# A change to a kernel

A Trainium2 kernel in raw Bass. Each change is traced through the code before it is run; then its result is given, and at the end why.

## The kernel

This version passes the check below. Parts that the changes do not touch are left out, as marked.

~~~python
from contextlib import ExitStack
import concourse.bass as bass
from concourse import mybir
F32 = mybir.dt.float32
F16 = mybir.dt.float16
BF16 = mybir.dt.bfloat16
I32 = mybir.dt.int32
U8 = mybir.dt.uint8
ACT = mybir.ActivationFunctionType
ALU = mybir.AluOpType
AX = mybir.AxisListType
HEADS = 16
EPS = 1e-5
NEWTON = 3
RSQRT_SEED = float(0x5F3759DF)
LN_PARTS = 5 + 3 * NEWTON
class Group:
    def __init__(self, half, parity):
        self.half, self.parity = half, parity
    def after(self, k):
        s = self.parity + k
        return Group(self.half + s // 2, s % 2)
    @property
    def n(self):
        return self.half * 2 + self.parity
    def batch(self, b):
        return self.half * 4 + (2 * self.parity + b)
def bass_gated_cross_attention_ternary_ffn(
    nc: bass.Bass, x, ctx_in, mask, g_xattn, g_ffn, wq, wk, wv, wo, w1, b1, w2, b2, out
):
    B, S, D = x.shape
    C = ctx_in.shape[2]
    FF = w1.shape[0]
    P = 128
    HD = D // HEADS
    KD = D // P
    C1 = C - P
    T = 2 * S
    NG = B // 2
    UH = 4
    UNITS = HEADS // UH
    VC = 2 * HD + 1
    FB = FF // P
    QB = 4
    NQ = B // QB
    SCALE = float(HD) ** -0.5
    HR = 3 * HD
    SR = HR + 2
    RB = 64
    RK = 34
    MOVES = 4
    MAX_UNIT = 64.0
    LAG = 2
    HBUF = 4
    assert S == P and D == KD * P and 0 < C1 <= P and UH * S == 512 and B % 8 == 0 and FB % HBUF == 0
    x_v = x.rearrange("b s d -> s b d")
    out_v = out.rearrange("b s d -> s b d")
    ctx_v = ctx_in.rearrange("b s c -> s b c")
    with ExitStack() as top:
        def sem(name):
            return top.enter_context(nc.semaphore(name))
        def sb(name, shape, dt, where=top):
            return where.enter_context(nc.sbuf_tensor(name, shape, dt))
        xres = sb("xres", [P, B, D], F32)
        ident = sb("ident", [P, P], F32)
        ident16 = sb("ident16", [P, P], F16)
        ones = sb("ones", [P, P], F32)
        gates = sb("gates", [P, 4], F32)
        stats = sb("stats", [P, QB, 6], F32)
        meanvar = sb("meanvar", [P, QB, 2], F32)
        rstd = sb("rstd", [P, 3, QB], F32)
        norm = sb("norm", [P, 2, QB], F32)
        wstat = sb("wstat", [P, 8], F32)
        gate_x, gate_f = gates[:, 2:3], gates[:, 3:4]
        one = ExitStack()
        q_rows, k_rows = [None] * 2, [None] * 2
        for p in range(2):
            q_rows[p] = sb(f"q_rows{p}", [P, 2, HEADS, S], F16, one)
            k_rows[p] = sb(f"k_rows{p}", [P, 2, HEADS, S], F16, one)
        wq_sb = sb("wq_sb", [P, KD, D], F32, one)
        wk_sb = sb("wk_sb", [P, 2, D], F32, one)
        wv_sb = sb("wv_sb", [P, 2, D], F32, one)
        wo_sb = sb("wo_sb", [P, KD, D], F32, one)
        vmask = sb("vmask", [P, B], F32, one)
        escale = sb("escale", [P, B], F32, one)
        masks = [sb(f"masks{p}", [P, 4], F32, one) for p in range(2)]
        ctx_sb = [sb(f"ctx_sb{p}", [P, 2, C], F32, one) for p in range(2)]
        xln = sb("xln", [P, 2, D], F32, one)
        xlnT = sb("xlnT", [P, KD, T], F32, one)
        ctxT = [sb(f"ctxT{p}", [P, 2, T], F32, one) for p in range(2)]
        q16 = [sb(f"q16_{p}", [P, 2, 2, KD, S], F16, one) for p in range(2)]
        k16 = sb("k16", [P, 2, 2, KD, S], F16, one)
        v16 = [sb(f"v16_{p}", [P, 2, HEADS, VC], F16, one) for p in range(2)]
        prob = [sb(f"prob{p}", [P, UH * S], F32, one) for p in range(UNITS)]
        probl = [sb(f"probl{p}", [P, UH * S], F16, one) for p in range(UNITS)]
        wq_raw = prob[0][:].rearrange("p (k n) -> p k n", k=KD)
        wk_raw = prob[1][:].rearrange("p (k n) -> p k n", k=2)
        smax = sb("smax", [P, 2, HEADS], F32, one)
        smax16 = sb("smax16", [P, 2, 2 * HEADS], F16, one)
        smaxT = [sb(f"smaxT{p}", [2 * HEADS, S], F16, one) for p in range(2)]
        rsum = sb("rsum", [P, 2, HEADS], F32, one)
        attn = [sb(f"attn{p}", [P, HEADS, HD], F32, one) for p in range(2)]
        attnT = sb("attnT", [P, KD, S], F32, one)
        maskT = attnT[:, 0, :]
        one.close()
        two = ExitStack()
        w1_raw = sb("w1_raw", [P, FB, D], F32, two)
        w2_raw = sb("w2_raw", [P, KD, FF], F32, two)
        w_neg = sb("w_neg", [P, FB * D], F16, two)
        w1_t = sb("w1_t", [P, FB, D], F16, two)
        w2_t = sb("w2_t", [P, KD, FF], F16, two)
        w1T = sb("w1T", [P, KD, FF], F16, two)
        w2T = sb("w2T", [P, FB, D], F16, two)
        b1_sb = sb("b1_sb", [P, FB], F32, two)
        b2_sb = sb("b2_sb", [P, D], F32, two)
        b2g = sb("b2g", [P, D], F32, two)
        yln = sb("yln", [P, QB, D], F32, two)
        y16 = [sb(f"y16_{p}", [P, 2, KD, QB * S], F16, two) for p in range(2)]
        hid = [sb(f"hid{p}", [P, QB * S], F32, two) for p in range(HBUF)]
        hidl = [sb(f"hidl{p}", [P, QB * S], F16, two) for p in range(HBUF)]
        ystage = [sb(f"ystage{p}", [P, QB, D], F32, two) for p in range(2)]
        two.close()
        bank = [top.enter_context(nc.psum_tensor(f"bank{i}", [P, 512], F32)) for i in range(8)]
        tr_bank, pj_bank = bank[0], bank[1]
        sm_bank, st_bank, pv_bank = bank[2:4], bank[4:6], bank[6:8]
        yt_bank, h_bank = bank[0:2], bank[2:4]
        y_bank = [bank[4:6], bank[6:8]]
        consts_set, k_rows_set = sem("consts_set"), sem("k_rows_set")
        weights_in = sem("weights_in")
        patterns_set = sem("patterns_set")
        mask_in = sem("mask_in")
        mask_f32 = sem("mask_f32")
        mask_transposed = sem("mask_transposed")
        mask_copied = sem("mask_copied")
        mask_counted = sem("mask_counted")
        mask_set = sem("mask_set")
        masks_picked, v_masked = sem("masks_picked"), sem("v_masked")
        gates_in = sem("gates_in")
        gates_set = sem("gates_set")
        x_in = sem("x_in")
        ctx_loaded = [sem(f"ctx_loaded{p}") for p in range(2)]
        ln_step = sem("ln_step")
        ln_ready, ln_done = sem("ln_ready"), sem("ln_done")
        x_transposed, xT_copied = sem("x_transposed"), sem("xT_copied")
        ctx_transposed, ctxT_copied = sem("ctx_transposed"), sem("ctxT_copied")
        q_made, q_high, q_split = sem("q_made"), sem("q_high"), sem("q_split")
        k_made, k_high, k_split = sem("k_made"), sem("k_high"), sem("k_split")
        v_made, v_high, v_split = sem("v_made"), sem("v_high"), sem("v_split")
        q_moved = [sem(f"q_moved{b}") for b in range(2)]
        k_moved = [sem(f"k_moved{b}") for b in range(2)]
        weights_permuted = sem("weights_permuted")
        rough_scored, max_taken = sem("rough_scored"), sem("max_taken")
        max_rounded, max_split = sem("max_rounded"), sem("max_split")
        max_transposed, maxT_copied = sem("max_transposed"), sem("maxT_copied")
        max_moved = [sem(f"max_moved{b}") for b in range(2)]
        scored, exp_done, prob_split = sem("scored"), sem("exp_done"), sem("prob_split")
        weighed, norm_read, norm_done = sem("weighed"), sem("norm_read"), sem("norm_done")
        attn_transposed, attnT_copied = sem("attn_transposed"), sem("attnT_copied")
        projected, x1_done = sem("projected"), sem("x1_done")
        ffn_in, b1_in, ffn_b2_in = sem("ffn_in"), sem("b1_in"), sem("ffn_b2_in")
        w_step, w_summed, w_ternary = sem("w_step"), sem("w_summed"), sem("w_ternary")
        w_transposed, wT_copied = sem("w_transposed"), sem("wT_copied")
        b2_scaled = sem("b2_scaled")
        y_step, y_ready, y_done = sem("y_step"), sem("y_ready"), sem("y_done")
        y_transposed, y_high, y_split = sem("y_transposed"), sem("y_high"), sem("y_split")
        biased = sem("biased")
        h_made, gelu_done, h_split = sem("h_made"), sem("gelu_done"), sem("h_split")
        h_used, y_added = sem("h_used"), sem("y_added")
        y_out = [sem(f"y_out{p}") for p in range(2)]
        NC_SETS = 3
        def move_parts(sp, g, b, parts, src, dst, moved):
            for r, part in zip((0, HD, 2 * HD, RB), parts):
                sp.dma_start(dst[g.parity][r:r + HD, b], src[:, part, b]).then_inc(moved[b], 16)
        def move_heads(sp, g, b, split, free):
            if free is not None:
                sp.wait_ge(scored, free)
            sp.wait_ge(q_split, split)
            move_parts(sp, g, b, (0, 1, 0, 0), q16[g.parity], q_rows, q_moved)
            sp.wait_ge(k_split, split)
            move_parts(sp, g, b, (0, 0, 1, 0), k16, k_rows, k_moved)
        def move_max(sp, g, b, copied):
            sp.wait_ge(maxT_copied, copied)
            sp.dma_start(q_rows[g.parity][HR:SR, b], smaxT[b][:]).then_inc(max_moved[b], 16)
        def load_x(sp, half):
            sp.dma_start(xres[:, bass.ds(half * QB, QB), :], x_v[:, bass.ds(half * QB, QB), :]).then_inc(x_in, 16)
        def load_ctx(sp, g):
            sp.dma_start(ctx_sb[g.parity][:], ctx_v[:, bass.ds(g.batch(0), 2), :]).then_inc(
                ctx_loaded[g.parity], 16)
        def sp_group(sp, g, left):
            first = isinstance(g.half, int) and g.n == 0
            def held(value):
                return value if isinstance(value, int) else sp.snap(value)
            split1, split2 = held(g.n + 2), held(g.n + 3)
            scored_before = None if first else held(2 * UNITS * g.n)
            scored_b0 = held((g.n + 3) * (2 * UNITS) - 5 * UNITS)
            max_b1, max_b0 = held(g.batch(1) + 1), held(g.batch(0) + 3)
            x_past = held(g.half + 3) if g.parity == 1 else None
            if g.parity == 1 and left >= 6:
                sp.wait_ge(ln_ready, x_past)
                load_x(sp, g.half + 3)
            if left >= 3:
# ... lines 202 to 210 left out
        def transpose_x(pe, g, tr_free):
            for busy in tr_free:
                pe.wait_ge(*busy)
            pe.wait_ge(ln_done, 2 * (g.n + 1))
            for k in range(KD):
                for b in range(2):
                    last = pe.transpose(tr_bank[:, k * T + b * S:k * T + (b + 1) * S],
                                        xln[:, b, k * P:(k + 1) * P], ident[:])
            last.then_inc(x_transposed, 1)
            return [(xT_copied, g.n + 1)]
        def transpose_ctx(pe, g, tr_free):
            for busy in tr_free:
                pe.wait_ge(*busy)
            pe.wait_ge(ctx_loaded[g.parity], 16 * (g.half + 1))
            for b in range(2):
                pe.transpose(tr_bank[:, b * S:(b + 1) * S], ctx_sb[g.parity][:, b, 0:P], ident[:])
            for b in range(2):
                last = pe.transpose(tr_bank[0:C1, T + b * S:T + (b + 1) * S],
                                    ctx_sb[g.parity][:, b, P:C], ident[:])
            last.then_inc(ctx_transposed, 1)
            return [(ctxT_copied, g.n + 1)]
        def project_q(pe, g, m):
            if m == 0:
                pe.wait_ge(xT_copied, g.n + 1)
            for k in range(KD):
                last = pe.matmul(pj_bank[:, m * T:(m + 1) * T], wq_sb[:, k, m * P:(m + 1) * P],
                                 xlnT[:, k, :], start=(k == 0), stop=(k == KD - 1))
            if m == KD - 1:
                last.then_inc(q_made, 1)
        def project_k(pe, g, m):
            if m == 0:
                pe.wait_ge(ctxT_copied, g.n + 1)
            for k, rows in enumerate((P, C1)):
                last = pe.matmul(pj_bank[:, m * T:(m + 1) * T], wk_sb[0:rows, k, m * P:(m + 1) * P],
                                 ctxT[g.parity][0:rows, k, :], start=(k == 0), stop=(k == 1))
            if m == KD - 1:
                last.then_inc(k_made, 1)
        def project_v(pe, g, b):
            for k, rows in enumerate((P, C1)):
                last = pe.matmul(pj_bank[:, b * D:(b + 1) * D], ctxT[g.parity][0:rows, k, b * S:(b + 1) * S],
                                 wv_sb[0:rows, k, :], start=(k == 0), stop=(k == 1))
            if b == 1:
                last.then_inc(v_made, 1)
        def rough_free(pe, g, b, u):
            n = g.batch(b) * UNITS + u
            if not (isinstance(n, int) and n < 2):
                pe.wait_ge(max_taken, n - 1)
            if u == 0:
                pe.wait_ge(k_moved[b], 16 * MOVES * (g.n + 1))
                pe.wait_ge(q_moved[b], 16 * MOVES * (g.n + 1))
        def rough_head(pe, g, b, u, c):
            return pe.matmul(sm_bank[u % 2][:, c * S:(c + 1) * S], q_rows[g.parity][RB:RB + RK, b, u * UH + c, :],
                             k_rows[g.parity][RB:RB + RK, b, u * UH + c, :], start=True, stop=True)
        def rough_scores(pe, g, b, u):
            rough_free(pe, g, b, u)
            for c in range(UH):
                last = rough_head(pe, g, b, u, c)
            last.then_inc(rough_scored, 1)
        def transpose_max(pe, g, b, tr_free):
            for busy in tr_free:
                pe.wait_ge(*busy)
            n = g.batch(b)
            pe.wait_ge(max_split, n + 1)
            pe.transpose(tr_bank[0:2 * HEADS, 0:S // 2].bitcast(F16), smax16[:, b, :],
                         ident16[:]).then_inc(max_transposed, 1)
            return [(maxT_copied, n + 1)]
        def scores(pe, g, b, u, rough=None):
            n = g.batch(b) * UNITS + u
            if rough is not None:
                rough_free(pe, *rough)
            if u == 0:
# ... lines 282 to 284 left out
            for c in range(UH):
                if rough is not None:
                    made = rough_head(pe, *rough, c)
                    if c == UH - 1:
# ... lines 289 to 293 left out
        def weigh(pe, g, b, u):
            n = g.batch(b)
            half, c0 = u // 2, u % 2 * UH
            pe.wait_ge(prob_split, n * UNITS + (u + 1))
            if b == 0 and u == 0:
                pe.wait_ge(v_masked, g.n + 1)
# ... lines 300 to 309 left out
        def transpose_attn(pe, n, b, tr_free):
            for busy in tr_free:
                pe.wait_ge(*busy)
            pe.wait_ge(norm_done, 2 * n + 2)
            for k in range(KD):
                last = pe.transpose(tr_bank[:, k * S:(k + 1) * S],
                                    attn[b][:].rearrange("p h d -> p (h d)")[:, k * P:(k + 1) * P], ident[:])
            last.then_inc(attn_transposed, 1)
            return [(attnT_copied, n + 1)]
        def project_out(pe, n, tr_free):
            for busy in tr_free:
                pe.wait_ge(*busy)
            pe.wait_ge(attnT_copied, n + 1)
            for k in range(KD):
                last = pe.matmul(tr_bank[:, 0:D], attnT[:, k, :], wo_sb[:, k, :], start=(k == 0),
                                 stop=(k == KD - 1))
            last.then_inc(projected, 1)
            return [(x1_done, n + 1)]
        def pe_first(pe):
            pe.wait_ge(consts_set, NC_SETS)
# ... lines 330 to 333 left out
            g0, g1 = Group(0, 0), Group(0, 1)
            pe.wait_ge(ln_done, 2)
            tr = transpose_x(pe, g0, [])
            pe.wait_ge(weights_in, 16 * 6)
# ... lines 338 to 356 left out
            project_k(pe, g1, 0)
            for u in range(2, UNITS):
                rough_scores(pe, g0, 0, u)
            project_k(pe, g1, 1)
# ... lines 361 to 363 left out
        def pe_group(pe, g, left):
            first = isinstance(g.half, int) and g.n == 0
            before, g1, g2 = g.after(-1), g.after(1), g.after(2)
            tr = [(maxT_copied, 1)] if first else []
            scores(pe, g, 0, 0, (g, 1, 2))
            if not first:
# ... lines 370 to 374 left out
            if left >= 2:
# ... lines 376 to 378 left out
                project_q(pe, g2, 1)
            scores(pe, g, 0, 2, (g1, 0, 0) if left >= 1 else None)
            weigh(pe, g, 0, 0)
            tr = transpose_max(pe, g, 1, tr)
            scores(pe, g, 0, 3, (g1, 0, 1) if left >= 1 else None)
            weigh(pe, g, 0, 1)
            if not first:
                tr = transpose_attn(pe, g.batch(0) - 1, 1, tr)
            if left >= 2:
                pe.wait_ge(q_split, g.n + 3)
                project_k(pe, g2, 0)
                project_k(pe, g2, 1)
            scores(pe, g, 1, 0, (g1, 0, 2) if left >= 1 else None)
            weigh(pe, g, 0, 2)
            if not first:
                tr = project_out(pe, g.batch(0) - 1, tr)
            scores(pe, g, 1, 1, (g1, 0, 3) if left >= 1 else None)
            weigh(pe, g, 0, 3)
            if left >= 3:
                tr = transpose_x(pe, g.after(3), tr)
            scores(pe, g, 1, 2, (g1, 1, 0) if left >= 1 else None)
            weigh(pe, g, 1, 0)
            if left >= 1:
                tr = transpose_max(pe, g1, 0, tr)
                if left >= 2:
                    pe.wait_ge(k_split, g.n + 3)
                else:
                    pe.wait_ge(v_split, g.n + 1)
                project_v(pe, g1, 0)
            scores(pe, g, 1, 3, (g1, 1, 1) if left >= 1 else None)
            weigh(pe, g, 1, 1)
            tr = transpose_attn(pe, g.batch(0), 0, tr)
            if left >= 1:
                project_v(pe, g1, 1)
            if left == 0:
                tr = project_out(pe, g.batch(0), tr)
                for u in range(2, UNITS):
                    weigh(pe, g, 1, u)
                tr = transpose_attn(pe, g.batch(1), 1, tr)
                project_out(pe, g.batch(1), tr)
        def apply_x(act, g):
            act.wait_ge(ln_ready, g.half + 1)
            if not (isinstance(g.half, int) and g.n == 0):
                act.wait_ge(x_transposed, g.n)
            for b in range(2):
                r = 2 * g.parity + b
                act.activation(xln[:, b, :], row_of(g.batch(b)), ACT.Identity, bias=norm[:, 1, r:r + 1],
                               scale=norm[:, 0, r:r + 1]).then_inc(ln_done, 1)
        def copy_xT(act, g):
            act.wait_ge(x_transposed, g.n + 1)
            if not (isinstance(g.half, int) and g.n == 0):
                act.wait_ge(q_made, g.n)
            act.copy(xlnT[:].rearrange("p k t -> p (k t)"), tr_bank[:]).then_inc(xT_copied, 1)
        def copy_ctxT(act, g):
            act.wait_ge(ctx_transposed, g.n + 1)
            if not (isinstance(g.half, int) and g.n < 2):
                act.wait_ge(v_made, g.n - 1)
            act.copy(ctxT[g.parity][:, 0, :], tr_bank[:, 0:T])
            act.copy(ctxT[g.parity][0:C1, 1, :], tr_bank[0:C1, T:2 * T]).then_inc(ctxT_copied, 1)
        def by_batch(psum):
            return psum[:].rearrange("p (m b s) -> p b m s", m=KD, b=2)
        def high_q(act, g):
            act.wait_ge(q_made, g.n + 1)
            if not (isinstance(g.half, int) and g.n < 2):
                for b in range(2):
                    act.wait_ge(q_moved[b], 16 * MOVES * (g.n - 1))
            act.copy(q16[g.parity][:, 0], by_batch(pj_bank)).then_inc(q_high, 1)
        def high_k(act, g):
            act.wait_ge(k_made, g.n + 1)
            if not (isinstance(g.half, int) and g.n == 0):
                for b in range(2):
                    act.wait_ge(k_moved[b], 16 * MOVES * g.n)
            act.copy(k16[:, 0], by_batch(pj_bank)).then_inc(k_high, 1)
        def high_v(act, g):
            act.wait_ge(v_made, g.n + 1)
            if not (isinstance(g.half, int) and g.n < 2):
                act.wait_ge(weighed, 2 * UNITS * (g.n - 1))
            act.wait_ge(masks_picked, g.n + 1)
            for b in range(2):
                last = act.activation(v16[g.parity][:, b, :, 0:HD],
                                      pj_bank[:, b * D:(b + 1) * D].rearrange("p (h d) -> p h d", h=HEADS),
                                      ACT.Identity, bias=0.0, scale=masks[g.parity][:, b:b + 1])
            last.then_inc(v_high, 1)
        def copy_maxT(act, g, b):
            n = g.batch(b)
            act.wait_ge(max_transposed, n + 1)
            if not (isinstance(g.half, int) and g.n == 0):
                act.wait_ge(max_moved[b], 16 * g.n)
            act.copy(smaxT[b][:],
                     tr_bank[0:2 * HEADS, 0:S // 2].bitcast(F16)).then_inc(maxT_copied, 1)
        def exponentials(act, g, b, u):
            n = g.batch(b) * UNITS + u
            act.wait_ge(scored, n + 1)
            if not (isinstance(n, int) and n < UNITS):
                act.wait_ge(weighed, n - (UNITS - 1))
            act.activation(prob[u][:], st_bank[u % 2][:], ACT.Exp, bias=0.0,
                           scale=masks[g.parity][:, 2 + b:3 + b]).then_inc(exp_done, 1)
        def copy_attnT(act, n):
            act.wait_ge(attn_transposed, n + 1)
            if not (isinstance(n, int) and n == 0):
                act.wait_ge(projected, n)
            act.copy(attnT[:].rearrange("p k t -> p (k t)"), tr_bank[:, 0:KD * S]).then_inc(attnT_copied, 1)
# ... lines 481 to 528 left out
        def ln_part(dve, i, rows, step, base, ready):
            half, y, t = (rstd[:, k, :] for k in range(3))
            if i > 0:
                dve.wait_ge(step, base + i)
            if i == 0:
                for b, row in enumerate(rows):
                    last = dve.bn_stats(stats[:, b, :], row)
            elif i == 1:
                dve.tensor_copy(t, stats[:, :, 1])
                for b in range(QB):
                    last = dve.bn_aggr(meanvar[:, b, :], stats[:, b, :])
            elif i == 2:
                dve.tensor_scalar(half, meanvar[:, :, 1], EPS, -0.5, ALU.add, ALU.mult)
                last = dve.tensor_scalar(t, meanvar[:, :, 1], EPS, None, ALU.add)
            elif i == 3:
                last = dve.tensor_scalar(y.bitcast(I32), t.bitcast(I32), -0.5, RSQRT_SEED, ALU.mult, ALU.add)
            elif i == LN_PARTS - 1:
                dve.scalar_tensor_tensor(norm[:, 1, :], meanvar[:, :, 0], -1.0, norm[:, 0, :], ALU.mult,
                                         ALU.mult).then_inc(ready, 1)
                return
            elif i % 3 == 1:
                last = dve.tensor_tensor(t, y, y, ALU.mult)
            elif i % 3 == 2:
                last = dve.tensor_tensor(t, t, half, ALU.mult)
            else:
                last = dve.scalar_tensor_tensor(norm[:, 0, :] if i == LN_PARTS - 2 else y, t, 1.5, y, ALU.add,
                                                ALU.mult)
            last.then_inc(step, 1)
        def row_of(batch):
            return xres[:, bass.ds(batch, 1), :].rearrange("p o d -> p (o d)")
        def norm_x(dve, half, parts):
            for i in parts:
                if i == 0:
                    dve.wait_ge(x_in, 16 * (half + 1))
                if i == LN_PARTS - 2 and not (isinstance(half, int) and half == 0):
                    dve.wait_ge(ln_done, QB * half)
                rows = [row_of(half * QB + b) for b in range(QB)] if i == 0 else ()
                ln_part(dve, i, rows, ln_step, half * (LN_PARTS - 1), ln_ready)
        def low_q(dve, g):
            dve.wait_ge(q_high, g.n + 1)
            for b in range(2):
                last = dve.tensor_tensor(q16[g.parity][:, 1, b], by_batch(pj_bank)[:, b], q16[g.parity][:, 0, b],
                                         ALU.subtract)
            last.then_inc(q_split, 1)
        def low_k(dve, g):
            dve.wait_ge(k_high, g.n + 1)
            for b in range(2):
                last = dve.tensor_tensor(k16[:, 1, b], by_batch(pj_bank)[:, b], k16[:, 0, b], ALU.subtract)
            last.then_inc(k_split, 1)
        def pick_masks(pool, g):
            if not (isinstance(g.half, int) and g.n < 2):
                pool.wait_ge(weighed, 2 * UNITS * (g.n - 1))
            for c, source in ((0, vmask), (2, escale)):
                last = pool.tensor_tensor(masks[g.parity][:, c:c + 2], source[:, bass.ds(g.batch(0), 2)],
                                          ones[:, 0:2], ALU.mult)
            last.then_inc(masks_picked, 1)
            pool.wait_ge(masks_picked, g.n + 1)
            for b in range(2):
                last = pool.tensor_tensor(v16[g.parity][:, b, :, 2 * HD], ones[:, 0:HEADS],
                                          masks[g.parity][:, b:b + 1].to_broadcast([P, HEADS]), ALU.mult)
            last.then_inc(v_masked, 1)
        def low_v(dve, g):
            dve.wait_ge(v_high, g.n + 1)
            for b in range(2):
                last = dve.scalar_tensor_tensor(
                    v16[g.parity][:, b, :, HD:2 * HD],
                    pj_bank[:, b * D:(b + 1) * D].rearrange("p (h d) -> p h d", h=HEADS),
                    masks[g.parity][:, b:b + 1], v16[g.parity][:, b, :, 0:HD], ALU.mult, ALU.subtract)
            last.then_inc(v_split, 1)
        def take_max(dve, g, b, u):
            n = g.batch(b) * UNITS + u
            dve.wait_ge(rough_scored, n + 1)
            dve.tensor_reduce(smax[:, b, u * UH:(u + 1) * UH],
                              sm_bank[u % 2][:].rearrange("p (h j) -> p h j", h=UH), AX.X,
                              ALU.max).then_inc(max_taken, 1)
        def round_max(dve, g, b):
            n = g.batch(b)
            dve.wait_ge(max_taken, (n + 1) * UNITS)
            dve.tensor_scalar(smax16[:, b, 0:HEADS], smax[:, b, :], 1.0 / MAX_UNIT, None,
                              ALU.mult).then_inc(max_rounded, 1)
        def low_max(dve, g, b):
            n = g.batch(b)
            dve.wait_ge(max_rounded, n + 1)
            dve.scalar_tensor_tensor(smax16[:, b, HEADS:2 * HEADS], smax[:, b, :], 1.0 / MAX_UNIT,
                                     smax16[:, b, 0:HEADS], ALU.mult, ALU.subtract).then_inc(max_split, 1)
        HB = HEADS // 2
        def read_weighed(dve, n, b, half):
            heads = slice(half * HB, (half + 1) * HB)
            dve.wait_ge(weighed, n * UNITS + 2 * (half + 1))
            if not (isinstance(n, int) and n < 2):
                dve.wait_ge(attn_transposed, n - 1)
            pv = pv_bank[half][:, 0:HB * VC].rearrange("p (h c) -> p h c", h=HB)
            dve.reciprocal(rsum[:, b, heads], pv[:, :, 2 * HD])
            dve.tensor_reduce(attn[b][:, heads, :],
                              pv[:, :, 0:2 * HD].rearrange("p h (two d) -> p h d two", two=2), AX.X,
                              ALU.add).then_inc(norm_read, 1)
        def normalise(dve, n, b, half):
            heads = slice(half * HB, (half + 1) * HB)
            dve.wait_ge(norm_read, n * 2 + (half + 1))
            dve.tensor_tensor(attn[b][:, heads, :], attn[b][:, heads, :],
                              rsum[:, b, heads].unsqueeze(2).to_broadcast([P, HB, HD]),
                              ALU.mult).then_inc(norm_done, 1)
        def add_attention(dve, n):
            dve.wait_ge(projected, n + 1)
            row = xres[:, bass.ds(n, 1), :].rearrange("p o d -> p (o d)")
            dve.scalar_tensor_tensor(row, tr_bank[:, 0:D], gate_x, row, ALU.mult, ALU.add).then_inc(x1_done, 1)
        def dve_first(dve):
            dve.memset(ones[:], 1.0).then_inc(consts_set, 1)
            dve.wait_ge(mask_in, 16)
            dve.tensor_copy(maskT, escale[:].bitcast(U8)[:, 0:B]).then_inc(mask_f32, 1)
            g0, g1 = Group(0, 0), Group(0, 1)
            norm_x(dve, 0, range(LN_PARTS))
            dve.wait_ge(mask_transposed, 1)
            dve.tensor_copy(vmask[:], st_bank[0][:, 0:B]).then_inc(mask_copied, 1)
            dve.wait_ge(weights_in, 16 * 6)
            for raw, w in ((wq_raw, wq_sb), (wk_raw, wk_sb)):
                for k in range(2):
                    rows = C1 if raw is wk_raw and k == 1 else P
                    for m in range(KD):
                        last = dve.tensor_copy(
                            w[0:rows, k, m * P:(m + 1) * P].rearrange("p (d j) -> p d j", d=HD),
                            raw[0:rows, k, :].rearrange("p (j m d) -> p m d j", m=KD, d=HD)[:, m])
                    last.then_inc(weights_permuted, 1)
            dve.wait_ge(mask_counted, 1)
            dve.tensor_scalar(maskT, st_bank[1][:, 0:B], 0.5, None, ALU.is_lt)
            dve.tensor_scalar(escale[:], st_bank[1][:, 0:B], 0.5, SCALE, ALU.is_gt, ALU.mult).then_inc(mask_f32, 1)
            dve.wait_ge(mask_f32, 2)
            dve.tensor_tensor(vmask[:], vmask[:], maskT, ALU.max).then_inc(mask_set, 1)
            dve.wait_ge(mask_set, 1)
            low_q(dve, g0)
            dve.wait_ge(gates_set, 1)
            low_k(dve, g0)
            norm_x(dve, 1, range(0, LN_PARTS - 2))
            low_v(dve, g0)
            norm_x(dve, 1, range(LN_PARTS - 2, LN_PARTS))
            low_q(dve, g1)
            for u in range(UNITS):
                take_max(dve, g0, 0, u)
            round_max(dve, g0, 0)
            low_max(dve, g0, 0)
            low_k(dve, g1)
            for u in range(2):
                take_max(dve, g0, 1, u)
        def dve_group(dve, g, left):
            first = isinstance(g.half, int) and g.n == 0
            g1, g2 = g.after(1), g.after(2)
            def norm(i):
                if left == 0:
                    norm_y(dve, Group(0, 0), (i,))
                if g.parity == 0 and left >= 4:
                    norm_x(dve, g.half + 2, (i,))
            norm(0)
            take_max(dve, g, 1, 2)
            if not first:
                add_attention(dve, g.batch(0) - 2)
            norm(1)
            take_max(dve, g, 1, 3)
            round_max(dve, g, 1)
            norm(2)
            low_max(dve, g, 1)
            norm(3)
            if not first:
                read_weighed(dve, g.batch(0) - 1, 1, 1)
                normalise(dve, g.batch(0) - 1, 1, 1)
            if left >= 2:
                low_q(dve, g2)
            norm(4)
            if left >= 1:
                take_max(dve, g1, 0, 0)
            norm(5)
            if left >= 1:
                take_max(dve, g1, 0, 1)
            norm(6)
            read_weighed(dve, g.batch(0), 0, 0)
            norm(7)
            normalise(dve, g.batch(0), 0, 0)
            if left >= 1:
                take_max(dve, g1, 0, 2)
            if left >= 2:
                low_k(dve, g2)
            norm(8)
            if not first:
                add_attention(dve, g.batch(0) - 1)
            norm(9)
            if left >= 1:
                take_max(dve, g1, 0, 3)
                round_max(dve, g1, 0)
                low_max(dve, g1, 0)
            norm(10)
            read_weighed(dve, g.batch(0), 0, 1)
            norm(11)
            normalise(dve, g.batch(0), 0, 1)
            if left >= 1:
                take_max(dve, g1, 1, 0)
            norm(12)
            if left >= 1:
                take_max(dve, g1, 1, 1)
            norm(13)
            read_weighed(dve, g.batch(1), 1, 0)
            normalise(dve, g.batch(1), 1, 0)
            if left >= 1:
                low_v(dve, g1)
            if left == 0:
                sum_weights(dve, 0)
                add_attention(dve, g.batch(0))
                read_weighed(dve, g.batch(1), 1, 1)
                normalise(dve, g.batch(1), 1, 1)
                sum_weights(dve, 1)
                add_attention(dve, g.batch(1))
        def low_prob(pool, g, b, u):
            n = g.batch(b) * UNITS + u
            pool.wait_ge(exp_done, n + 1)
            pool.tensor_tensor(probl[u][:], prob[u][:], prob[u][:].bitcast(BF16)[:, 1::2],
                               ALU.subtract).then_inc(prob_split, 1)
        def pool_group(pool, g, left):
            for b in range(2):
                for u in range(UNITS):
                    low_prob(pool, g, b, u)
                    if b == 1 and u == 0 and left >= 1:
                        pick_masks(pool, g.after(1))
        def over_pairs(engine, do, pairs, apart=1):
            for s in range(2):
                do(engine, Group(0, s), 2 * pairs - 1 - s)
            with engine.Fori(1, pairs - apart) as i:
                for s in range(2):
                    do(engine, Group(i, s), 2 * apart + 1 - s)
            for r in range(pairs - apart, pairs):
                for s in range(2):
                    do(engine, Group(r, s), 2 * (pairs - r) - 1 - s)
        def over_groups(engine, do, apart=1):
            over_pairs(engine, do, NG // 2, apart)
        def steps(engine, do):
            over_pairs(engine, do, NQ // 2)
        def sum_weights(dve, i):
            dve.wait_ge(ffn_in, 16 * 2)
            dve.tensor_reduce(wstat[:, i:i + 1], (w1_raw, w2_raw)[i][:].rearrange("p a b -> p (a b)"), AX.X,
                              ALU.add, apply_absolute_value=True).then_inc(w_step, 1)
        def thresholds(dve):
            dve.wait_ge(w_summed, 1)
            dve.tensor_scalar(wstat[:, 2:4], h_bank[0][:, 0:2], 0.5 / float(FF * D), 0.5e-8, ALU.mult,
                              ALU.max).then_inc(w_step, 1)
            dve.wait_ge(w_step, 3)
            dve.tensor_scalar(wstat[:, 4:6], wstat[:, 2:4], -1.0, None, ALU.mult).then_inc(w_step, 1)
            dve.wait_ge(w_step, 4)
        def make_ternary(dve, i):
            raw, tern = ((w1_raw, w1_t), (w2_raw, w2_t))[i]
            flat = raw[:].rearrange("p a b -> p (a b)")
            if i:
                dve.wait_ge(w_ternary, i)
            dve.tensor_scalar(w_neg[:], flat, wstat[:, 4 + i:5 + i], None, ALU.is_lt).then_inc(w_step, 1)
            dve.wait_ge(w_step, 5 + i)
            dve.scalar_tensor_tensor(tern[:].rearrange("p a b -> p (a b)"), flat, wstat[:, 2 + i:3 + i],
                                     w_neg[:], ALU.is_gt, ALU.subtract).then_inc(w_ternary, 1)
        def scale_b2(dve):
            dve.wait_ge(ffn_b2_in, 16)
            dve.tensor_scalar(b2g[:], b2_sb[:], gate_f, None, ALU.mult).then_inc(b2_scaled, 1)
        def prepare_weights_pe(pe):
            pe.wait_ge(w_step, 2)
# ... lines 787 to 805 left out
        def prepare_weights_act(act):
            flat = [w1T[:, k, :] for k in range(KD)] + [
                w2T[:, 4 * q:4 * q + 4, :].rearrange("p f d -> p (f d)") for q in range(FB // 4)]
            for q, dst in enumerate(flat):
                act.wait_ge(w_transposed, q + 1)
                act.copy(dst, y_bank[0][q % 2][:].bitcast(F16)).then_inc(wT_copied, 1)
                if q == 1:
                    act.wait_ge(b1_in, 16)
                    for f in range(LAG):
                        gelu(act, Group(0, 0), f)
        def norm_y(dve, g, parts):
            for i in parts:
                if i == LN_PARTS - 2:
                    if isinstance(g.half, int) and g.n == 0:
                        dve.wait_ge(ln_done, B)
                    else:
                        dve.wait_ge(y_done, QB * g.n)
                rows = [row_of(g.n * QB + b) for b in range(QB)] if i == 0 else ()
                ln_part(dve, i, rows, y_step, g.n * (LN_PARTS - 1), y_ready)
        def apply_y(act, g, batches):
            act.wait_ge(y_ready, g.n + 1)
            if not (isinstance(g.half, int) and g.n == 0):
                act.wait_ge(y_transposed, KD * g.n)
            for b in batches:
                act.activation(yln[:, b, :], row_of(g.n * QB + b), ACT.Identity, bias=norm[:, 1, b:b + 1],
                               scale=norm[:, 0, b:b + 1]).then_inc(y_done, 1)
        def transpose_y(pe, g):
            pe.wait_ge(y_done, QB * (g.n + 1))
            for k in range(KD):
                if not (isinstance(g.half, int) and g.n == 0):
                    pe.wait_ge(y_split, KD * g.n)
                for b in range(QB):
                    last = pe.transpose(yt_bank[k][:, b * S:(b + 1) * S], yln[:, b, k * P:(k + 1) * P], ident[:])
                last.then_inc(y_transposed, 1)
        def high_y(act, g):
            for k in range(KD):
                act.wait_ge(y_transposed, KD * g.n + (k + 1))
                if k == 0 and not (isinstance(g.half, int) and g.n < 2):
                    act.wait_ge(h_made, FB * (g.n - 1))
                act.copy(y16[g.parity][:, 0, k, :], yt_bank[k][:]).then_inc(y_high, 1)
        def low_y(dve, g):
            for k in range(KD):
                dve.wait_ge(y_high, KD * g.n + (k + 1))
                dve.tensor_tensor(y16[g.parity][:, 1, k, :], yt_bank[k][:], y16[g.parity][:, 0, k, :],
                                  ALU.subtract).then_inc(y_split, 1)
# ... lines 851 to 863 left out
        def gelu(act, g, f):
            n = g.n * FB + f
            act.wait_ge(h_made, n + 1)
            if not (isinstance(n, int) and n < HBUF):
                act.wait_ge(h_used, n - (HBUF - 1))
            act.activation(hid[f % HBUF][:], h_bank[f % 2][:], ACT.Gelu, bias=b1_sb[:, f:f + 1]).then_inc(gelu_done, 1)
        def low_h(dve, g, f):
            n = g.n * FB + f
            dve.wait_ge(gelu_done, n + 1)
            dve.tensor_tensor(hidl[f % HBUF][:], hid[f % HBUF][:], hid[f % HBUF][:].bitcast(BF16)[:, 1::2],
                              ALU.subtract).then_inc(h_split, 1)
        def second(pe, g, f):
            n = g.n * FB + f
            if f == 0 and not (isinstance(g.half, int) and g.n < 2):
                pe.wait_ge(y_added, QB * (g.n - 1))
            pe.wait_ge(h_split, n + 1)
            for b in range(QB):
                o = y_bank[g.parity][b // 2][:, (b % 2) * D:(b % 2 + 1) * D]
                high = hid[f % HBUF][:].bitcast(BF16)[:, 2 * b * S + 1:2 * (b + 1) * S:2]
                pe.matmul(o, high, w2T[:, f, :], start=(f == 0 and b % 2 == 0), stop=False, skip_group_check=True)
                last = pe.matmul(o, hidl[f % HBUF][:, b * S:(b + 1) * S], w2T[:, f, :], start=False,
                                 stop=(f == FB - 1), skip_group_check=True)
            last.then_inc(h_used, 1)
        def pe_step(pe, g, left):
            first = isinstance(g.half, int) and g.n == 0
            for f in range(FB):
# ... lines 890 to 893 left out
                if f >= LAG:
                    second(pe, g, f - LAG)
                elif not first:
                    second(pe, g.after(-1), FB - LAG + f)
                if f == FB - 2 and left >= 1:
# ... lines 899 to 902 left out
        def act_step(act, g, left):
            first = isinstance(g.half, int) and g.n == 0
            for f in range(FB):
                if not (first and f < LAG):
                    gelu(act, g, f)
                if f in (4, 5) and left >= 1:
                    apply_y(act, g.after(1), range((f - 4) * QB // 2, (f - 3) * QB // 2))
                if f == FB - 2 and left >= 1:
                    high_y(act, g.after(1))
        def add_y(dve, g, batches):
            dve.wait_ge(h_used, FB * (g.n + 1))
            dve.wait_ge(biased, g.n + 1)
            if not (isinstance(g.half, int) and g.n < 2):
                dve.wait_ge(y_out[g.parity], 16 * g.half)
            for b in batches:
                o = y_bank[g.parity][b // 2][:, (b % 2) * D:(b % 2 + 1) * D]
                dve.scalar_tensor_tensor(ystage[g.parity][:, b, :], o, gate_f,
                                         xres[:, bass.ds(g.n * QB + b, 1), :].rearrange("p o d -> p (o d)"),
                                         ALU.mult, ALU.add).then_inc(y_added, 1)
        def dve_step(dve, g, left):
            first = isinstance(g.half, int) and g.n == 0
            for f in range(FB):
                low_h(dve, g, f)
                if f < 4 and left >= 1:
                    norm_y(dve, g.after(1), (range(0, 2), range(2, 6), range(6, 10), range(10, LN_PARTS))[f])
                if f in (4, 5) and not first:
                    add_y(dve, g.after(-1), range((f - 4) * QB // 2, (f - 3) * QB // 2))
                if f == FB - 2 and left >= 1:
                    low_y(dve, g.after(1))
            if left == 0:
                add_y(dve, g, range(QB))
        def pool_step(pool, g, left):
            pool.wait_ge(y_done, QB * (g.n + 1))
            rows = xres[:, bass.ds(g.n * QB, QB), :]
            pool.tensor_tensor(rows, rows, b2g[:].unsqueeze(1).to_broadcast([P, QB, D]), ALU.add).then_inc(biased, 1)
        def sp_step(sp, g, left):
            sp.wait_ge(y_added, QB * (g.n + 1))
            sp.dma_start(out_v[:, bass.ds(g.n * QB, QB), :], ystage[g.parity][:]).then_inc(y_out[g.parity], 16)
        block = top.enter_context(nc.Block())
        @block.sync
        def _(sp):
            sp.dma_start(escale[:].bitcast(U8)[:, 0:S], mask).then_inc(mask_in, 16)
            load_x(sp, 0)
            load_ctx(sp, Group(0, 0))
            sp.dma_start(wq_raw, wq.rearrange("(k p) n -> p k n", p=P)).then_inc(weights_in, 16)
            sp.dma_start(wk_raw[:, 0, :], wk[0:P, :]).then_inc(weights_in, 16)
            sp.dma_start(wk_raw[0:C1, 1, :], wk[P:C, :]).then_inc(weights_in, 16)
            sp.dma_start(wv_sb[:, 0, :], wv[0:P, :]).then_inc(weights_in, 16)
            sp.dma_start(wv_sb[0:C1, 1, :], wv[P:C, :]).then_inc(weights_in, 16)
            sp.dma_start(wo_sb[:], wo.rearrange("(k p) n -> p k n", p=P)).then_inc(weights_in, 16)
            load_ctx(sp, Group(0, 1))
            sp.dma_start(gates[:, 0:1], g_xattn.partition_broadcast(P)).then_inc(gates_in, 16)
            sp.dma_start(gates[:, 1:2], g_ffn.partition_broadcast(P)).then_inc(gates_in, 16)
            sp.wait_ge(ln_ready, 1)
            load_x(sp, 1)
            sp.wait_ge(ctx_transposed, 1)
            load_ctx(sp, Group(1, 0))
            sp.wait_ge(k_rows_set, 3)
            for b in range(2):
                move_heads(sp, Group(0, 0), b, 1, None)
            sp.wait_ge(ln_ready, 2)
            load_x(sp, 2)
            sp.wait_ge(rough_scored, 1)
            move_max(sp, Group(0, 0), 0, 1)
            sp.wait_ge(k_rows_set, 6)
            move_heads(sp, Group(0, 1), 0, 2, None)
            over_groups(sp, sp_group, 3)
            sp.wait_ge(scored, 2 * UNITS * (NG - 1))
            sp.dma_start(w1_raw[:], w1.rearrange("(f p) d -> p f d", p=P)).then_inc(ffn_in, 16)
            sp.dma_start(w2_raw[:], w2.rearrange("(k p) f -> p k f", p=P)).then_inc(ffn_in, 16)
            sp.wait_ge(x1_done, B)
            with nc.allow_non_contiguous_dma(reason="1024 biases, one a row"):
                sp.dma_start(b1_sb[:], b1.rearrange("(f p) -> p f", p=P)).then_inc(b1_in, 16)
            sp.dma_start(b2_sb[:], b2.partition_broadcast(P)).then_inc(ffn_b2_in, 16)
            steps(sp, sp_step)
            for p in range(2):
                sp.wait_ge(y_out[p], 16 * (NQ // 2))
        @block.gpsimd
        def _(pool):
            pool.memset(ident[:], 0.0).then_inc(consts_set, 1)
            pool.wait_ge(consts_set, 2)
            pool.affine_select(out=ident[:], in_=ident[:], compare_op=ALU.not_equal, fill=1.0, base=0,
                               pattern=[[-1, P]], channel_multiplier=1).then_inc(patterns_set, 1)
            pool.wait_ge(patterns_set, 1)
            pool.tensor_copy(ident16[:], ident[:]).then_inc(consts_set, 1)
            pool.wait_ge(consts_set, NC_SETS)
            for p in range(2):
                for dst in (q_rows, k_rows):
                    pool.memset(dst[p][RB:P].rearrange("p b h s -> p (b h s)"), 0.0).then_inc(k_rows_set, 1)
                pool.memset(k_rows[p][32:64].rearrange("p b h s -> p (b h s)"), -MAX_UNIT).then_inc(k_rows_set, 1)
            pool.wait_ge(k_rows_set, 6)
            pool.wait_ge(mask_set, 1)
            pick_masks(pool, Group(0, 0))
            over_groups(pool, pool_group)
            pool.wait_ge(b2_scaled, 1)
            steps(pool, pool_step)
        @block.tensor
        def _(pe):
            pe_first(pe)
            over_groups(pe, pe_group, 2)
            prepare_weights_pe(pe)
            steps(pe, pe_step)
        @block.scalar
        def _(act):
            act_first(act)
            over_groups(act, act_group, 2)
            act.wait_ge(x1_done, B)
            apply_y(act, Group(0, 0), range(QB))
            high_y(act, Group(0, 0))
            prepare_weights_act(act)
            steps(act, act_step)
        @block.vector
        def _(dve):
            dve_first(dve)
            over_groups(dve, dve_group, 2)
            dve.wait_ge(x1_done, B)
            thresholds(dve)
            make_ternary(dve, 0)
            low_y(dve, Group(0, 0))
            make_ternary(dve, 1)
            scale_b2(dve)
            steps(dve, dve_step)
_INS = ["x", "ctx_768", "mask_BxS2_bf1", "g_xattn", "g_ffn", "L0_xattn_Wq", "L0_xattn_Wk", "L0_xattn_Wv",
        "L0_xattn_Wo", "L0_ffn_W1", "L0_ffn_b1", "L0_ffn_W2", "L0_ffn_b2"]
_OUTS = [((128, 128, 256), "float32")]
def kernel(**inputs):
    import numpy as _np
    import concourse.bacc as _bacc
    from concourse import mybir as _mybir
    from concourse.bass_utils import run_bass_kernel_spmd as _run
    nc = _bacc.Bacc("TRN2", target_bir_lowering=False, num_devices=1)
    arrays, args = {}, []
    for name in _INS:
        a = _np.ascontiguousarray(inputs[name])
        arrays[f"in_{name}_dram"] = a
        args.append(nc.dram_tensor(f"in_{name}_dram", a.shape, _mybir.dt.from_np(a.dtype), kind="ExternalInput").ap())
    for i, (shape, dtype) in enumerate(_OUTS):
        dt = _mybir.dt.from_np(_np.dtype(dtype))
        args.append(nc.dram_tensor(f"out_{i}_dram", shape, dt, kind="ExternalOutput").ap())
    bass_gated_cross_attention_ternary_ffn(nc, *args)
    r = _run(nc, [arrays], core_ids=[0])
    got = tuple(r.results[0][f"out_{i}_dram"] for i in range(len(_OUTS)))
    return got[0]
~~~

## The check

Each version is built for the chip and then run in the instruction-level simulator with its race detector on. The run must end, and the outputs must be finite and agree with the reference within bounds. A version can fail by a data race, a semaphore race, a deadlock, NaN or inf, wrong values, a read of memory that it has not written, or a refusal by the build. The simulator fills memory that was never written with NaN and refuses most reads of bytes that still belong to an earlier tile.

## Change 1, to the kernel above

~~~diff
--- before.py
+++ after.py
@@ -14,6 +14,8 @@
 NEWTON = 3
 RSQRT_SEED = float(0x5F3759DF)
 LN_PARTS = 5 + 3 * NEWTON
+SEED_PARTS = 3
+ROOT_PARTS = 2 + 4 * NEWTON
 class Group:
     def __init__(self, half, parity):
         self.half, self.parity = half, parity
@@ -70,6 +72,7 @@
         meanvar = sb("meanvar", [P, QB, 2], F32)
         rstd = sb("rstd", [P, 3, QB], F32)
         norm = sb("norm", [P, 2, QB], F32)
+        newton = sb("newton", [P, 5, QB], F32)
         wstat = sb("wstat", [P, 8], F32)
         gate_x, gate_f = gates[:, 2:3], gates[:, 3:4]
         one = ExitStack()
@@ -141,6 +144,7 @@
         ctx_loaded = [sem(f"ctx_loaded{p}") for p in range(2)]
         ln_step = sem("ln_step")
         ln_ready, ln_done = sem("ln_ready"), sem("ln_done")
+        seed_step, root_seeded, root_step = sem("seed_step"), sem("root_seeded"), sem("root_step")
         x_transposed, xT_copied = sem("x_transposed"), sem("xT_copied")
         ctx_transposed, ctxT_copied = sem("ctx_transposed"), sem("ctxT_copied")
         q_made, q_high, q_split = sem("q_made"), sem("q_high"), sem("q_split")
@@ -564,6 +568,49 @@
                     dve.wait_ge(ln_done, QB * half)
                 rows = [row_of(half * QB + b) for b in range(QB)] if i == 0 else ()
                 ln_part(dve, i, rows, ln_step, half * (LN_PARTS - 1), ln_ready)
+        def seed_x(dve, half, i):
+            past = half - 2
+            if i == 0:
+                dve.wait_ge(x_in, 16 * (half + 1))
+                for b in range(QB):
+                    last = dve.bn_stats(stats[:, b, :], row_of(half * QB + b))
+            elif i == 1:
+                if not (isinstance(half, int) and half == 2):
+                    dve.wait_ge(ln_ready, half)
+                dve.wait_ge(seed_step, past * (SEED_PARTS - 1) + 1)
+                dve.tensor_copy(rstd[:, 2, :], stats[:, :, 1])
+                for b in range(QB):
+                    last = dve.bn_aggr(meanvar[:, b, :], stats[:, b, :])
+            else:
+                dve.wait_ge(seed_step, past * (SEED_PARTS - 1) + 2)
+                dve.tensor_scalar(newton[:, 0, :], meanvar[:, :, 1], EPS, None, ALU.add).then_inc(root_seeded, 1)
+                return
+            last.then_inc(seed_step, 1)
+        def root_x(pool, half, i):
+            shifted, y, hv, t, mean = (newton[:, k, :] for k in range(5))
+            past = half - 2
+            if i == 0:
+                pool.wait_ge(root_seeded, past + 1)
+                pool.tensor_scalar(y.bitcast(I32), shifted.bitcast(I32), -0.5, RSQRT_SEED, ALU.mult, ALU.add)
+                pool.tensor_scalar(mean, meanvar[:, :, 0], -1.0, None, ALU.mult)
+                last = pool.tensor_scalar(hv, shifted, -0.5, None, ALU.mult)
+            else:
+                pool.wait_ge(root_step, past * (ROOT_PARTS - 1) + i)
+                if i == ROOT_PARTS - 1:
+                    pool.tensor_tensor(norm[:, 1, :], norm[:, 0, :], mean, ALU.mult).then_inc(ln_ready, 1)
+                    return
+                if i == ROOT_PARTS - 2:
+                    pool.wait_ge(ln_done, QB * half)
+                    last = pool.tensor_tensor(norm[:, 0, :], y, t, ALU.mult)
+                elif i % 4 == 1:
+                    last = pool.tensor_tensor(t, y, y, ALU.mult)
+                elif i % 4 == 2:
+                    last = pool.tensor_tensor(t, t, hv, ALU.mult)
+                elif i % 4 == 3:
+                    last = pool.tensor_scalar(t, t, 1.5, None, ALU.add)
+                else:
+                    last = pool.tensor_tensor(y, y, t, ALU.mult)
+            last.then_inc(root_step, 1)
         def low_q(dve, g):
             dve.wait_ge(q_high, g.n + 1)
             for b in range(2):
@@ -675,8 +722,8 @@
             def norm(i):
                 if left == 0:
                     norm_y(dve, Group(0, 0), (i,))
-                if g.parity == 0 and left >= 4:
-                    norm_x(dve, g.half + 2, (i,))
+                if g.parity == 0 and left >= 4 and i < SEED_PARTS:
+                    seed_x(dve, g.half + 2, i)
             norm(0)
             take_max(dve, g, 1, 2)
             if not first:
@@ -744,6 +791,10 @@
             for b in range(2):
                 for u in range(UNITS):
                     low_prob(pool, g, b, u)
+                    k = b * UNITS + u
+                    if g.parity == 0 and left >= 4 and k >= 1:
+                        for i in range(2 * k - 2, 2 * k):
+                            root_x(pool, g.half + 2, i)
                     if b == 1 and u == 0 and left >= 1:
                         pick_masks(pool, g.after(1))
         def over_pairs(engine, do, pairs, apart=1):
~~~

### Trace

1. The hunks in order:
   - New constants: `SEED_PARTS = 3` and `ROOT_PARTS = 2 + 4 * NEWTON` = 14.
   - New SBUF tensor `newton` [128, 5, 4] F32, 80 bytes a partition, at the top level.
   - New semaphores `seed_step`, `root_seeded`, `root_step`.
   - New `seed_x` on Vector. It touches `stats`, `rstd`, `meanvar` and `newton[:, 0]`.
   - New `root_x` on Pool. It touches `newton`, `meanvar` and `norm`, and increments `ln_ready`.
   - `dve_group`: `norm_x` for `g.half + 2` becomes `seed_x` for i = 0, 1, 2.
   - `pool_group`: two `root_x` parts after each `low_prob` with k = 1..7, under `g.parity == 0 and left >= 4`.

2. Space. xres is 128·256·4 = 131072. The other old top-level tensors are 512+256+512+16+96+32+48+32+32 = 1536, giving 132608. Phase one:
   - The q/k rows take 32768, the weights 8192, vmask and escale 1024, and masks 32.
   - `ctx_sb` takes 16·C, xln and xlnT 4096, ctxT 4096, q16 4096, k16 2048, and v16 4224.
   - prob takes 8192, probl 4096, the smax group and rsum 896, attn 2048, and attnT 1024.

   That is 76832 + 16·C, so 209440 + 16·C before and 80 bytes more after. The value of C is not printed. Under the about 212,800 bytes that the Trainium skill's SBUF page leaves (224 KiB less 16 KiB scratch, about 208 KiB), the old kernel fits for C up to about 208, and the new one for C up to about 202. Only a C in the narrow range between these two would fit before the change and be refused after it. Phase two is about 71.7 KB on the same base and fits. The names `w1_raw` and `w2_raw` still lie over the 16384 bytes of `q_rows0` and `k_rows0`.

3. Arithmetic of `root_x`. Part 0 makes y, -mean and hv = -0.5·(var+eps). Parts 1, 5 and 9 make y², parts 2, 6 and 10 multiply by hv, and parts 3, 7 and 11 add 1.5. Parts 4 and 8 update y, part 12 writes `norm[:, 0]` and part 13 writes `norm[:, 1]`. That is three Newton rounds, as before. Pool operands are all SBUF, so its ban on PSUM is not met. The seed's int32 view is the expression Vector used. The calls `range(2 * k - 2, 2 * k)` for k = 1..7 give exactly 0..13.

4. Are the Pool steps ordered? Parts 0..12 increment `root_step` 13 times, and part i waits `past * (ROOT_PARTS - 1) + i`. For half 2 the values are 1..13. Part 0 increments only on its third instruction. Each Q7 core serves its own partitions in order, and completion needs all eight, so the two earlier writes are covered. `seed_x` increments `seed_step` twice per half, and its waits are 1 and 2 for half 2, then 3 and 4 for half 3. Both counts agree.

5. Could Vector overwrite `meanvar` or `newton[:, 0]` while Pool reads them? For half 3 and later, part 1 has `dve.wait_ge(ln_ready, half)`, which means Pool's part 13 of the previous half has finished. The name `norm` is guarded by `pool.wait_ge(ln_done, QB * half)` in part 12, the old Vector condition. That wait also orders Pool's third `ln_ready` increment after Vector's two, because ACT applied half 1 only after `ln_ready` reached 2. These close, provided Pool really runs each half.

6. Which halves does each engine run? Sizes: B = 128, NG = 64, pairs = 32. `over_pairs` passes a fixed `left` inside its `Fori`: `do(engine, Group(i, s), 2 * apart + 1 - s)`.
   - Vector: `over_groups(dve, dve_group, 2)`. Half 0 is peeled with left = 63. The loop covers halves 1..29 with left = 5 at s = 0, so `left >= 4` holds and `seed_x` is emitted for halves 3..31. The tail at r = 30 has left 3 and r = 31 has left 1, so nothing more. Seeds cover 2..31, all that are needed.
   - SP: `over_groups(sp, sp_group, 3)` passes left = 6 at s = 1 for halves 1..28, matching its `left >= 6`.
   - Pool: `over_groups(pool, pool_group)`, with the default `apart=1`. Half 0 is peeled with left = 63, so root parts for half 2 are emitted. The loop covers halves 1..30 with left = 2·1 + 1 - 0 = 3 at s = 0.

7. Does the Pool loop body then hold any `root_x`? The guard is `g.parity == 0 and left >= 4 and k >= 1`. At s = 0 left is 3, which is false. At s = 1 parity is 1, also false. The tail pair r = 31 has left = 1 and 0, both false. The old Pool body tested only `left >= 1`, so an apart of 1 served it. No other line calls `root_x`, and the call `over_groups(pool, pool_group)` is not in the diff.

8. Counting `ln_ready`: Vector increments it for halves 0 and 1 in `dve_first`, and Pool once for half 2 in its group 0. The value stops at 3, because `norm_x` is no longer called in the groups and `norm_y` increments `y_ready`.

9. Who waits for 4?
   - SP at group (1, 1): `x_past = held(g.half + 3)` = 4, then `sp.wait_ge(ln_ready, x_past)` with left = 6. It never passes, so SP sends neither x for half 4 nor the later head moves.
   - Vector at group (2, 0): `seed_x` of half 4 waits `ln_ready >= 4` in part 1, and before that x_in for half 4, which SP never loads.
   - ACT: `apply_x` for a half-3 group waits `g.half + 1` = 4. Its exact place in `act_group` is left out, but `transpose_x` on PE needs its `ln_done`.

   The SP wait is in printed lines and suffices. PE then starves on `k_moved` and `q_moved`, and the other engines follow.

10. Could the first group hang sooner, or a race come first? For Pool group 0, part 0 needs `root_seeded` = 1. Vector gives it at `norm(2)`, after rough maxima issued beside `scores(g, 0, 0)` and `scores(g, 0, 1)`, none of which needs Pool's later work. Part 12 needs `ln_done` = 8, and PE's `transpose_x(g.after(3))` already demands that before `scores(g, 1, 2)`. Half 2 completes and `ln_ready` = 3. SP at group (0, 1) passes its wait for 3. No race appears up to that point.

11. Weighing: arithmetic, step counts and buffer reuse hold for the one half Pool processes. The missing root parts for halves 3..31 are certain on every schedule. The space question touches only a narrow range of C. The forecast is a hang, with SP held at `ln_ready >= 4` while the value stays at 3.

Verdict before the run: it deadlocks (chance of passing: 2 in 100).

### Result

The version deadlocked.

~~~text
DeadlockException: Deadlock detected!
simulate(): machine quiescent with 9 timeline(s) still parked — deadlock:
  The program has branches, so an instruction said to be still to come may never run.
  Core 0: SP is stuck at I-5985 (FusedRegOps, just before kernel.py:189): ln_ready (Sem118) is 3 and must be >= 4. Everything found on this core that adds to it has run; DVE I-4608 (TensorScalarPtr, kernel.py:550) is the last in program order.
  Core 0: ACT is stuck at I-3866 (RegisterAlu, just before kernel.py:429): ln_ready (Sem118) is 3 and must be >= 4. Everything found on this core that adds to it has run; DVE I-4608 (TensorScalarPtr, kernel.py:550) is the last in program order.
  Core 0: DVE is stuck at I-5016 (TensorReduce, kernel.py:648): rough_scored (Sem141) is 34 and must be >= 35. PE I-1299 (Matmult, kernel.py:266) adds 1 on each pass of its loop, and PE is stuck in that loop at I-1725; 41 more instructions would add to it.
  Core 0: PL is stuck at I-650 (TensorTensor, kernel.py:788): exp_done (Sem150) is 28 and must be >= 29. ACT I-3680 (Activation, kernel.py:478) adds 1 on each pass of its loop, and ACT is stuck in that loop at I-3866; 47 more instructions would add to it.
  Core 0: PE is stuck at I-1725 (EventSemaphore, just before kernel.py:266): max_moved1 (Sem148
~~~

## Trying a fix

Steps 6 to 9 found this: `ln_ready` is 3 and SP and ACT need 4, because Pool's loop body gets `left` 3 against `left >= 4`. `over_groups(pool, pool_group)` needs an apart of 2, like Vector's; loosening the guard would emit roots for half 32, which nothing seeds.

~~~diff
--- before.py
+++ after.py
@@ -1045,5 +1045,5 @@
             pool.wait_ge(mask_set, 1)
             pick_masks(pool, Group(0, 0))
-            over_groups(pool, pool_group)
+            over_groups(pool, pool_group, 2)
             pool.wait_ge(b2_scaled, 1)
             steps(pool, pool_step)
~~~

With an apart of 2, Pool's loop covers halves 1 to 29 with `left` 5 at s = 0, so roots follow for halves 3 to 31, exactly those Vector seeds. The tail, with `left` 3 and less, needs none. Part 12's `ln_done` wait falls after the group's last `low_prob`, as in half 2. New exposure: register-held counts in Pool's loop, and values of the Pool roots, compared only now. Both look sound. Chance of passing: 88 in 100.

The patched version passed the check.

The run confirms that the count alone was at fault: with one argument changed, every half finishes and the values from Pool's roots stay within the bounds, in the simulator and not on a chip. It cures the fault and keeps the whole change; no order is added. Pool's loop makes one pass fewer, and one more pair is unrolled behind it. The run does not test other values of C.

## Why change 1 failed

The rule comes from the code: a loop body is emitted once, with a fixed `left`, so `apart` must suit the largest `left` that a guard in that body tests.

Before the change `norm_x` made these increments on Vector, whose `over_groups(dve, dve_group, 2)` suits `left >= 4`. The work moved and its guard went along, but not the `apart`. A chip would be harmed too: the debugging page of the Trainium skill lists unsatisfiable semaphore waits as a cause of hangs (not run).

The trace in hindsight. The forecast of a deadlock was right. Steps 6 to 8 decided it, and the message bears out their count.

Step 9 has a false statement, "PE then starves on `k_moved` and `q_moved`": the message has PE stuck on `max_moved1`. Which of SP's moves PE lacks first depends on left-out lines of `sp_group` and `scores`. Nor does Pool follow PE: it parked on `exp_done`, behind ACT, which waits for `ln_ready` itself. The same step lists a Vector wait at group (2, 0); Vector parked earlier, at `rough_scored` 35, in group (1, 1). ACT's place was left open there, and the result confirms its wait for 4.

The space doubt of step 2 is settled, because the version built and ran. Step 3's arithmetic was borne out only by the patched version, the first whose outputs were compared.

To carry over. When per-iteration work moves to another engine whose loop helper passes a fixed `left`, evaluate the moved guard with that engine's own `apart`, and count the increments against the first waits inside the loop.
